# A change to a kernel

A Trainium2 kernel in Tile for eight cores. Each change is traced through the code before it is run; then its result is given, and at the end why.

## The reference

~~~python
import numpy as np
import jax
import jax.numpy as jnp
def _softmax(x, axis=-1):
    return jax.nn.softmax(x, axis=axis)
def _gelu(x):
    return jax.nn.gelu(x, approximate=True)
def _silu(x):
    return jax.nn.silu(x)
def _sigmoid(x):
    return jax.nn.sigmoid(x)
def _layernorm(x, axis=-1, eps=1e-05):
    m = jnp.mean(x, axis=axis, keepdims=True)
    v = jnp.var(x, axis=axis, keepdims=True)
    return (x - m) / jnp.sqrt(v + eps)
def _scatter_add(tgt, idx, src, axis=0):
    return tgt.at[idx].add(src)
def _segment_sum(src, seg, n):
    return jax.ops.segment_sum(src, seg, n)
kernel_name = 'mk_seq_preln_d1_jaxref_r4_1837bf'
def setup_float32(seed: int=0):
    np.random.seed(seed)
    _w = jnp.asarray
    def _L0_attn_setup():
        import jax, jax.numpy as jnp
        import numpy as np
        MAX_WAVELENGTH = 10000.0
        NEG_INF = -1000000000.0
        def apply_rope(x):
            S, D = (x.shape[1], x.shape[-1])
            inv_freq = 1.0 / MAX_WAVELENGTH ** (jnp.arange(0, D, 2, dtype=jnp.float32) / D)
            t = jnp.arange(S, dtype=jnp.float32)[:, None] * inv_freq[None, :]
            emb = jnp.concatenate([t, t], axis=-1)
            cos = jnp.cos(emb)[None, :, None, :].astype(x.dtype)
            sin = jnp.sin(emb)[None, :, None, :].astype(x.dtype)
            x1, x2 = jnp.split(x, 2, axis=-1)
            rotated = jnp.concatenate([-x2, x1], axis=-1)
            return x * cos + rotated * sin
        key = jax.random.key(0)
        k1, k2, k3 = jax.random.split(key, 3)
        B, S, dim = (2, 512, 256)
        x = jax.random.normal(k1, (B, S, dim), dtype=jnp.float32)
        w_qkv = jax.random.normal(k2, (dim, 3 * dim), dtype=jnp.float32) * dim ** (-0.5)
        w_proj = jax.random.normal(k3, (dim, dim), dtype=jnp.float32) * dim ** (-0.5)
        b_proj = jnp.zeros((dim,), dtype=jnp.float32)
        return {'x': x, 'w_qkv': w_qkv, 'w_proj': w_proj, 'b_proj': b_proj}
    _L0_attn_in = _L0_attn_setup()
    def _L0_ffn_setup():
        import jax, jax.numpy as jnp
        import numpy as np
        INPUT_SIZE = 256
        OUTPUT_SIZE = 256
        key = jax.random.key(0)
        kx, kt, kp, ktn, kpn = jax.random.split(key, 5)
        x = jax.random.normal(kx, (8, 512, INPUT_SIZE), dtype=jnp.float32)
        theta = jax.random.normal(kt, (INPUT_SIZE, OUTPUT_SIZE), dtype=jnp.float32) * 0.02
        phi = jax.random.normal(kp, (INPUT_SIZE, OUTPUT_SIZE), dtype=jnp.float32) * 0.02
        theta_noise = jax.random.normal(ktn, (INPUT_SIZE, OUTPUT_SIZE), dtype=jnp.float32) * 0.01
        phi_noise = jax.random.normal(kpn, (INPUT_SIZE, OUTPUT_SIZE), dtype=jnp.float32) * 0.01
        return {'x': x, 'theta': theta, 'phi': phi, 'theta_noise': theta_noise, 'phi_noise': phi_noise}
    _L0_ffn_in = _L0_ffn_setup()
    _d = {'L0_attn_x': _L0_attn_in['x'], 'L0_attn_w_qkv': _L0_attn_in['w_qkv'], 'L0_attn_w_proj': _L0_attn_in['w_proj'], 'L0_attn_b_proj': _L0_attn_in['b_proj'], 'L0_ffn_theta': _L0_ffn_in['theta'], 'L0_ffn_phi': _L0_ffn_in['phi'], 'L0_ffn_theta_noise': _L0_ffn_in['theta_noise'], 'L0_ffn_phi_noise': _L0_ffn_in['phi_noise']}
    _x0 = _d['L0_attn_x']
    _d['L0_attn_x'] = jax.random.normal(jax.random.fold_in(jax.random.key(0), 1), (4, 2048, 256), dtype=_x0.dtype)
    del _x0
    return _d
def reference_float32(L0_attn_x, L0_attn_w_qkv, L0_attn_w_proj, L0_attn_b_proj, L0_ffn_theta, L0_ffn_phi, L0_ffn_theta_noise, L0_ffn_phi_noise):
    def _L0_attn_ref(x, w_qkv, w_proj, b_proj):
        import jax, jax.numpy as jnp
        import numpy as np
        MAX_WAVELENGTH = 10000.0
        NEG_INF = -1000000000.0
        def apply_rope(x):
            S, D = (x.shape[1], x.shape[-1])
            inv_freq = 1.0 / MAX_WAVELENGTH ** (jnp.arange(0, D, 2, dtype=jnp.float32) / D)
            t = jnp.arange(S, dtype=jnp.float32)[:, None] * inv_freq[None, :]
            emb = jnp.concatenate([t, t], axis=-1)
            cos = jnp.cos(emb)[None, :, None, :].astype(x.dtype)
            sin = jnp.sin(emb)[None, :, None, :].astype(x.dtype)
            x1, x2 = jnp.split(x, 2, axis=-1)
            rotated = jnp.concatenate([-x2, x1], axis=-1)
            return x * cos + rotated * sin
        B, S, dim = x.shape
        heads = 16
        head_dim = dim // heads
        scale = head_dim ** (-0.5)
        qkv = x @ w_qkv
        qkv = qkv.reshape(B, S, 3, heads, head_dim)
        Q, K, V = (qkv[:, :, 0], qkv[:, :, 1], qkv[:, :, 2])
        Q = apply_rope(Q)
        K = apply_rope(K)
        attn = jnp.einsum('bqhd,bkhd->bhqk', Q, K) * scale
        causal = jnp.tril(jnp.ones((S, S), dtype=bool))[None, None]
        attn = jnp.where(causal, attn, jnp.asarray(NEG_INF, attn.dtype))
        attn = jax.nn.softmax(attn, axis=-1)
        out = jnp.einsum('bhqk,bkhd->bqhd', attn, V).reshape(B, S, dim)
        return out @ w_proj + b_proj
    def _L0_ffn_ref(x, theta, phi, theta_noise, phi_noise):
        import jax, jax.numpy as jnp
        import numpy as np
        INPUT_SIZE = 256
        OUTPUT_SIZE = 256
        real = jnp.einsum('bti,io->bto', x, jnp.cos(theta + theta_noise))
        imag = jnp.einsum('bti,io->bto', x, jnp.sin(phi + phi_noise))
        return jnp.sqrt(real * real + imag * imag)
    x = L0_attn_x
    x = x + _L0_attn_ref(_layernorm(x, axis=-1), L0_attn_w_qkv, L0_attn_w_proj, L0_attn_b_proj)
    x = x + _L0_ffn_ref(_layernorm(x, axis=-1), L0_ffn_theta, L0_ffn_phi, L0_ffn_theta_noise, L0_ffn_phi_noise)
    return x
_drawn_inputs = setup_float32
def setup_float32(seed=0):
    import zlib
    import numpy as np
    out = dict(_drawn_inputs(seed))
    spreads = {'L0_attn_b_proj': (0.0, 0.1)}
    factors = {'L0_ffn_theta': 8.0, 'L0_ffn_theta_noise': 8.0}
    for name, (base, spread) in spreads.items():
        noise = np.random.default_rng([zlib.crc32(name.encode()), seed]).standard_normal(out[name].shape)
        drawn = base * np.exp(spread * noise) if base else spread * noise
        out[name] = jnp.asarray(drawn.astype(out[name].dtype))
    for name, factor in factors.items():
        out[name] = (out[name] * factor).astype(out[name].dtype)
    return out
def setup_inputs():
    return {k: jnp.asarray(v).astype(jnp.bfloat16) for k, v in setup_float32(0).items()}
def reference(**inputs):
    out = reference_float32(**{k: v.astype(jnp.float32) for k, v in inputs.items()})
    return jax.tree.map(lambda v: v.astype(jnp.bfloat16), out)
~~~

## The kernel

This version passes the check below. Parts that the changes do not touch are left out, as marked.

~~~python
from contextlib import ExitStack
import numpy as np
import concourse.bass as bass
from concourse import mybir
from concourse.replica_groups import get_cc_xor_peer_info
FP32 = mybir.dt.float32
BF16 = mybir.dt.bfloat16
I32 = mybir.dt.int32
ACT = mybir.ActivationFunctionType
ALU = mybir.AluOpType
ENG = mybir.EngineType
S = 2048
D = 256
H = 16
HD = 16
NCH = 4
TWO_PI = 6.283185307179586
SUM_LO = 1e-20
SUM_HI = 1e20
def input_shard_spec():
    return {"L0_attn_x": (("core_a", "core_b"), None, None)}
def _tables():
# ... lines 23 to 26 left out
    ext = np.tile(np.concatenate([np.cos(ang), np.sin(ang)], 0), (4, 1)).astype(bf)
# ... lines 28 to 36 left out
    bc = np.zeros((128, 4, 128))
# ... lines 38 to 41 left out
    sel = np.zeros((128, 128))
# ... lines 43 to 47 left out
def kernel(tc, ins, outs):
# ... lines 49 to 69 left out
    ):
        stack.enter_context(tc.manual_schedule(engines={ENG.Activation, ENG.PE, ENG.DVE, ENG.Pool}))
        xs = [cst.tile([128, 4, D], BF16, name=f"xs{c}") for c in range(NCH)]
        rope = [cst.tile([128, 512], BF16, name=f"rope{c}") for c in range(NCH)]
        ropeq = [cst.tile([128, 256], BF16, name=f"ropeq{c}") for c in range(NCH)]
        early_sb = cst.tile([128, 256], BF16, name="early_sb")
        late_sb = cst.tile([128, 1152], BF16, name="late_sb")
        ident, ssum = early_sb[:, 0:128], early_sb[:, 128:256]
        gat = lambda g: late_sb[:, g * 128 : g * 128 + 128]
        bcm = lambda g: late_sb[:, 512 + g * 128 : 640 + g * 128]
        sel = late_sb[:, 1024:1152]
        mask = cst.tile([128, 64], BF16, name="mask")
        mask2 = cst.tile([128, 2, 512], BF16, name="mask2")
        w_sb = cst.tile([128, 2, 3 * D], BF16, name="w_sb")
        wp_sb = cst.tile([128, 4, D], BF16, name="wp_sb")
        b_sb = cst.tile([1, D], BF16, name="b_sb")
        onec = cst.tile([128, 1], BF16, name="onec")
        nc.vector.memset(onec[:], 1.0)
        ones = cst.tile([1, 128], BF16, name="ones")
        nc.vector.memset(ones[:], 1.0)
        th = cst.tile([128, 4, 2, D], BF16, name="th")
        xown = cst.tile([128, 8, D], BF16, name="xown")
        zero = cst.tile([128, 512], BF16, name="zero")
        nc.vector.memset(zero[:], 0.0)
        mhalf = cst.tile([128, 4], FP32, name="mhalf")
# ... lines 95 to 97 left out
        def load_x(c, n=1):
            w = 4 // n
            for i in range(n):
                nc.sync.dma_start(
                    out=xs[c][:, i * w : i * w + w, :], in_=xv[:, 4 * c + i * w : 4 * c + i * w + w, :]
                )
        def load_rope(c):
            nc.sync.dma_start(out=rope[c][:], in_=rope_d[:, c * 512 : c * 512 + 512])
            nc.sync.dma_start(
                out=ropeq[c][:],
                in_=own_d[bass.ds(par, 1), :, c * 256 : c * 256 + 256].rearrange("q p n -> (q p) n"),
            )
        def load_x0(eng, i):
            eng.dma_start(out=xs[0][:, 2 * i : 2 * i + 2, :], in_=xv[:, 2 * i : 2 * i + 2, :])
        load_x0(nc.sync, 0)
# ... lines 113 to 132 left out
        warm = sps.tile([128, 2, 512], FP32, name="s")
        for i in range(10):
            nc.tensor.matmul(warm[:, i % 2, :], lhsT=zero[:, 0:128], rhs=zero[:], start=True, stop=True)
        wext = cst.tile([128, 2, 32, 32], BF16, name="wext")
        def expand_w():
            for kt in range(2):
                wv = w_sb[:, kt, 0:512].rearrange("p (h d) -> p h d", d=16)
                nc.vector.tensor_copy(wext[:, kt, :, 0:16], wv)
                nc.vector.tensor_copy(wext[:, kt, :, 24:32], wv[:, :, 0:8])
                nc.vector.tensor_scalar(wext[:, kt, :, 16:24], wv[:, :, 8:16], -1.0, None, ALU.mult)
        def wx(kind, kt, g):
            return wext[:, kt, 16 * kind + 4 * g : 16 * kind + 4 * g + 4, :].rearrange("p h d -> p (h d)")
        cs = cst.tile([128, 2, 2, D], BF16, name="cs")
        tf = wk.tile([128, 2, 512], FP32, name="tf", bufs=1)
        tn = wk.tile([128, 2, 512], I32, name="tn", bufs=1)
        half = wk.tile([128, 512], FP32, name="half", bufs=1)
        ang = {}
        def angle_sum():
            ang["ps"] = ps = sps.tile([128, 2, 512], FP32, name="s")
            for k in range(2):
                for j in range(2):
                    nc.tensor.matmul(
                        ps[:, k, :],
                        lhsT=ident,
                        rhs=th[:, 2 * k + j, :, :].rearrange("p a n -> p (a n)"),
                        start=j == 0,
                        stop=j == 1,
                    )
        def angle_round(k):
            nc.scalar.activation(tn[:, k], ang["ps"][:, k, :], ACT.Copy, scale=1.0 / TWO_PI)
        def angle_wrap(k):
            nc.vector.scalar_tensor_tensor(tf[:, k], tn[:, k], -TWO_PI, ang["ps"][:, k, :], ALU.mult, ALU.add)
        def angle_sin():
            nc.scalar.activation(half[:], tf[:, 0], ACT.Sin, scale=0.5)
            nc.scalar.activation(cs[:, :, 1, :], tf[:, 1].rearrange("p (a n) -> p a n", a=2), ACT.Sin)
        def angle_cos():
            h2 = half[:].rearrange("p (a n) -> p a n", a=2)
            nc.vector.scalar_tensor_tensor(cs[:, :, 0, :], h2, 2.0, h2, ALU.mult, ALU.mult)
        def load_late_weights():
            nc.gpsimd.memset(wp_sb[:], 0.0)
            for h in range(4):
                nc.gpsimd.dma_start(
                    out=wp_sb[32 * h : 32 * h + 16, :, :],
                    in_=wproj.rearrange("(g h d) n -> h d g n", g=4, h=4)[h],
                )
            nc.gpsimd.dma_start(out=b_sb[:], in_=bproj.rearrange("(o n) -> o n", o=1))
        xnT = [cst.tile([128, 2, 512], BF16, name=f"xnT{c}") for c in range(NCH)]
        kx = [cst.tile([128, 4, 512], BF16, name=f"kx{c}") for c in range(NCH)]
        qx = [cst.tile([128, 4, 256], BF16, name=f"qx{c}") for c in range(NCH)]
        vx = [cst.tile([128, 4, H, 32], BF16, name=f"vx{c}") for c in range(NCH)]
        rbuf = cst.tile([128, 4, 8, 2, D], BF16, name="rbuf")
        def ln_stats(src, n, tag):
            st = wk.tile([128, n, 6], FP32, name=f"st{tag}")
            mv = wk.tile([128, n, 2], FP32, name=f"mv{tag}")
            for i in range(n):
                nc.vector.bn_stats(st[:, i, :], src(i))
            for i in range(n):
                nc.vector.bn_aggr(mv[:, i, :], st[:, i, :])
            rs = wk.tile([128, n], FP32, name=f"rs{tag}")
            nc.gpsimd.tensor_scalar(rs[:], mv[:, :, 1], 1e-5, None, ALU.add)
            nc.gpsimd.tensor_tensor(rs[:], rs[:], mhalf[:, 0:n], ALU.pow)
            return mv, rs
        def sbank(dt=FP32):
            return sps.tile([128, 2, 512] if dt == FP32 else [128, 2, 1024], dt, name="s")
        turn = [0]
        def bank(early, dt=FP32):
            turn[0] += 1
            if early and turn[0] % 2:
                return sbank(dt)[:, 0, :]
            return bgps.tile([128, 512] if dt == FP32 else [128, 1024], dt, name="bg")[:]
        def prep_tasks(c, early):
            xn = wk.tile([128, 4, D], BF16, name="xn")
            qe = wk.tile([128, 4, 256], BF16, name="qe")
            sv = {}
            def stats():
                sv["s"] = ln_stats(lambda i: xs[c][:, i, :], 4, "a")
            def apply():
                mv, rs = sv["s"]
                for i in range(4):
                    eng = nc.vector if c == 0 or (c == 1 and i < 2) else nc.gpsimd
                    eng.tensor_scalar(
                        xn[:, i, :], xs[c][:, i, :], mv[:, i, 0:1], rs[:, i : i + 1], ALU.subtract, ALU.mult
                    )
            def vinit():
                nc.gpsimd.memset(vx[c][:, :, :, 17:32], 0.0)
                nc.gpsimd.memset(vx[c][:, :, :, 16:17], 1.0)
            def tr():
                tp = bank(early, BF16).rearrange("p (a t n) -> p a t n", a=2, t=4)
                for dt in range(2):
                    for t in range(4):
                        nc.tensor.transpose(tp[:, dt, t, :], xn[:, t, dt * 128 : dt * 128 + 128], ident)
                nc.vector.tensor_copy(xnT[c][:].rearrange("p a n -> p (a n)"), tp.rearrange("p a t n -> p (a t n)"))
            def k(g):
                kp = bank(early)
                for dt in range(2):
                    nc.tensor.matmul(kp, lhsT=wx(1, dt, g), rhs=xnT[c][:, dt, :], start=dt == 0, stop=dt == 1)
                nc.vector.tensor_mul(kx[c][:, g, :], kp, rope[c][:])
# ... lines 230 to 245 left out
            def q2(gp):
# ... lines 247 to 257 left out
                else:
                    nc.vector.tensor_copy(dst, qs)
            def v(tp):
                vp = bank(early)
                for t in range(2):
# ... lines 263 to 274 left out
        ob = {}
        on = {}
        acc2 = accps.tile([128, 2, 256], FP32, name="acc")
        def attn_steps(c, g):
# ... lines 279 to 287 left out
            if g == 0:
                ob[c] = wk.tile([128, 4, 256], BF16, name="ob")
            for step in steps:
                width = step[-1][2] + step[-1][1]
                pts = []
                def score(hp, step=step, width=width, pts=pts):
                    if True:
# ... lines 295 to 306 left out
                        pt = ptp.tile([128, 2, 512], BF16, name="pt")
                        nc.scalar.activation(pt[:, :, 0:width], sp[:, :, 0:width], ACT.Exp, scale=0.25)
                        pts.append(pt)
                def maskit(step=step, pts=pts):
                    for pt in pts:
                        if step[0][0] == 4 * c:
                            p2 = pt[:].rearrange("p h (s n) -> p h s n", s=2)[:, :, :, 0:64]
                            nc.vector.tensor_tensor(
                                p2, p2, mask[:].unsqueeze(1).unsqueeze(1).broadcast_to([128, 2, 2, 64]), ALU.mult
                            )
                            p1 = pt[:, :, 448:512]
                            nc.vector.tensor_tensor(p1, p1, mask[:].unsqueeze(1).broadcast_to([128, 2, 64]), ALU.mult)
                        elif step[0][0] == 4 * c + 2:
                            p1 = pt[:, :, 0:64]
                            meng.tensor_tensor(p1, p1, mask[:].unsqueeze(1).broadcast_to([128, 2, 64]), ALU.mult)
                def value(step=step, pts=pts, seen=seen):
                    acc = acc2[:, g % 2, :]
                    for i, (kb, w, col) in enumerate(step):
                        for h in range(4):
                            nc.tensor.matmul(
                                acc[32 * h : 32 * h + 32, 256 - w : 256],
                                lhsT=vx[kb // 4][:, kb % 4, 4 * g + h, :],
# ... lines 329 to 331 left out
                                tile_position=(0, 32 * h),
                                skip_group_check=True,
                            )
                    if seen + len(step) == nseg:
                        if c == NCH - 1 and g == 3:
                            for t in range(2):
                                nc.vector.tensor_copy(
                                    ob[c][:, g, t * 128 : t * 128 + 128], acc[:, t * 128 : t * 128 + 128]
                                )
                        else:
                            nc.vector.tensor_copy(ob[c][:, g, :], acc)
                res.append((score, maskit, value))
                seen += len(step)
            return res
        okay = cst.tile([128, 256], BF16, name="okay")
        nc.gpsimd.memset(okay[:], 1.0)
        def check_sums(rec):
            n = rec.shape[0]
            ok = okay[0:n, :]
            for lim, op in ((1.0 / SUM_HI, ALU.is_ge), (1.0 / SUM_LO, ALU.is_le)):
                eq = wk.tile([128, 256], BF16, name="eq")
                nc.gpsimd.tensor_scalar(eq[0:n, :], rec, lim, None, op)
                nc.gpsimd.tensor_tensor(ok, ok, eq[0:n, :], ALU.mult)
        flag = cst.tile([1, 16], I32, name="flag")
        nc.gpsimd.memset(flag[:], 0)
        flags = cst.tile([1, 8, 16], I32, name="flags")
        nc.gpsimd.memset(flags[:], 0)
        idle = cst.tile([1, 16], BF16, name="idle")
        idles = cst.tile([1, 8, 16], BF16, name="idles")
        nc.gpsimd.memset(idles[:], 0.0)
        anyflag = cst.tile([1, 1], I32, name="anyflag")
        us = {}
        def unsafe_min():
            us["red"] = red = wk.tile([128, 1], BF16, name="red")
            nc.vector.tensor_reduce(red[:], okay[:], mybir.AxisListType.X, ALU.min)
        def unsafe_count():
            us["cnt"] = cnt = bank(False)[0:1, 0:1]
            nc.tensor.matmul(cnt, lhsT=us["red"][:], rhs=onec[:], start=True, stop=True)
        def unsafe_flag():
            nc.vector.tensor_scalar(flag[:, 0:1], us["cnt"], 127.5, None, ALU.is_lt)
        def share_flag():
            cc = col["cc"]
            cc.remote_dma_broadcast_einops(flags[:], flag[:], remote_sem=cc.sems[-1], repeat="R p f -> S p R f")
            cc.wait_inc(cc.sems[-1], 16, acquire=[flags[:]])
        def any_flag():
            nc.vector.tensor_reduce(anyflag[:], flags[:, :, 0], mybir.AxisListType.X, ALU.max)
        def redo(c, t):
            acc = wk.tile([128, 4, 128], BF16, name="redo_o", bufs=1)
            sc = wk.tile([128, 2048], FP32, name="redo_s", bufs=1)
            pr = wk.tile([128, 2048], BF16, name="tn", bufs=1)
            neg = wk.tile([128, 512], FP32, name="half", bufs=1)
            nk = 512 * c + 512
            nc.vector.tensor_scalar(neg[:], mask2[:, t, :], -1.0, 1e30, ALU.add, ALU.mult)
            for g in range(4):
                for h in range(4):
                    r0 = 32 * h
                    for j in range(c + 1):
                        sp = bank(False)
                        nc.tensor.matmul(
                            sp,
                            lhsT=qx[c][r0 : r0 + 32, g, t * 128 : t * 128 + 128],
                            rhs=kx[j][r0 : r0 + 32, g, :],
                            start=True,
                            stop=True,
                            tile_position=(r0, 0),
                        )
                        dst = sc[:, j * 512 : j * 512 + 512]
                        if j < c:
                            nc.vector.tensor_copy(dst, sp)
                        else:
                            nc.vector.tensor_mul(dst, sp, mask2[:, t, :])
                            nc.vector.tensor_add(dst, dst, neg[:])
                    mx = wk.tile([128, 1], FP32, name="redo_x")
                    nc.vector.tensor_reduce(mx[:], sc[:, 0:nk], mybir.AxisListType.X, ALU.max)
                    nc.vector.tensor_scalar(mx[:], mx[:], -0.25, None, ALU.mult)
                    ls = wk.tile([128, 1], FP32, name="redo_l")
                    nc.scalar.activation(
                        pr[:, 0:nk], sc[:, 0:nk], ACT.Exp, bias=mx[:, 0:1], scale=0.25, accum_out=ls[:]
                    )
                    nc.vector.reciprocal(ls[:], ls[:])
                    nc.vector.tensor_scalar(pr[:, 0:nk], pr[:, 0:nk], ls[:, 0:1], None, ALU.mult)
                    op = bank(False)
                    for j in range(c + 1):
                        tp = sbank(BF16)[:, 0, 0:512]
                        for b in range(4):
                            col = j * 512 + b * 128
                            nc.tensor.transpose(tp[:, b * 128 : b * 128 + 128], pr[:, col : col + 128], ident)
                        pT = wk.tile([128, 512], BF16, name="redo_t")
                        nc.vector.tensor_copy(pT[:], tp)
                        for b in range(4):
                            nc.tensor.matmul(
                                op[r0 : r0 + 32, 0:128],
                                lhsT=vx[j][:, b, 4 * g + h, :],
                                rhs=pT[:, b * 128 : b * 128 + 128],
                                start=j == 0 and b == 0,
                                stop=j == c and b == 3,
                                tile_position=(0, r0),
                            )
                    nc.vector.tensor_copy(acc[r0 : r0 + 32, g, :], op[r0 : r0 + 32, 0:128])
            again = finish(c, t, acc)
            for k in ("proj", "center", "flip", "ffn", "total", "root", "close"):
                again[k]()
        def fallback():
            val = nc.values_load(anyflag[0:1, 0:1], min_val=0, max_val=1)
            with tc.If(val != 0, preferred_fallthrough_block=False):
                cc = col["cc"]
                nc.gpsimd.memset(rbuf[0:1].rearrange("p b t q d -> p (b t q) d")[:, :, 0:1], 0.0)
                nc.gpsimd.tensor_copy(idle[:], rbuf[0:1, 0, 0, 0, 0:16])
                cc.remote_dma_broadcast_einops(idles[:], idle[:], remote_sem=cc.sems[4], repeat="R p f -> S p R f")
                cc.wait_inc(cc.sems[4], 16, acquire=[idles[:]], block_collective=True)
                nc.gpsimd.tensor_copy(rbuf[0:1, 0, :, 0, 0:1], idles[0:1, :, 0:1])
                for c in range(NCH):
                    for t in range(2):
                        redo(c, t)
                send(3, range(8))
        def norm(c, gs):
            st = {}
            def n1():
                lp = bank(False)
                for g in gs:
                    nc.tensor.matmul(
                        lp[:, 0:256], lhsT=gat(g), rhs=ob[c][:, g, :], start=g == gs[0], stop=g == gs[-1]
                    )
                st["rec"] = rec = wk.tile([128, 256], BF16, name="rec")
                if len(gs) < 4:
                    nc.gpsimd.memset(rec[:], 0.0)
                with nc.allow_low_precision("bf16 like the probabilities"):
                    for t in range(2):
                        sl = (slice(0, 32 * len(gs)), slice(t * 128, t * 128 + 128))
                        nc.vector.reciprocal(rec[sl], lp[sl])
                check_sums(rec[0 : 32 * len(gs), :])
            def n2(gp):
                if gp[0] == 0:
                    on[c] = wk.tile([128, 4, 256], BF16, name="on")
                bp = bank(False)
                for i, g in enumerate(gp):
                    nc.tensor.matmul(bp[:, i * 256 : i * 256 + 256], lhsT=bcm(g), rhs=st["rec"][:], start=True, stop=True)
                n = len(gp)
                nc.vector.tensor_mul(
                    on[c][:, gp[0] : gp[0] + n, :],
                    bp[:, 0 : 256 * n].rearrange("p (g n) -> p g n", g=n),
                    ob[c][:, gp[0] : gp[0] + n, :],
                )
            return n1, n2
        def finish(c, t, again=None):
            st = {}
            tail = c == NCH - 1 and again is None
            tt = 2 * c + t
            def proj(gs=range(4)):
                if gs[0] == 0:
                    st["pp"] = (sbank()[:, t, :] if tail else bank(False))[:, 0:256]
                    nc.tensor.matmul(st["pp"], lhsT=ones[:], rhs=b_sb[:], start=True, stop=False)
                for g in gs:
                    nc.tensor.matmul(
                        st["pp"],
                        lhsT=on[c][:, g, t * 128 : t * 128 + 128] if again is None else again[:, g, :],
                        rhs=wp_sb[:, g, :],
                        start=False,
                        stop=g == 3,
                    )
            def center():
                st["x1"] = x1 = wk.tile([128, D], FP32, name=f"x1{t}")
                nc.vector.tensor_add(x1[:], st["pp"], xown[:, tt, :])
                bs = wk.tile([128, 6], FP32, name=f"bs{t}")
                mv = wk.tile([128, 2], FP32, name=f"mw{t}")
                nc.vector.bn_stats(bs[:], x1[:])
                nc.vector.bn_aggr(mv[:], bs[:])
                st["xc"] = xc = wk.tile([128, D], BF16, name=f"xc{t}")
                nc.vector.tensor_scalar(xc[:], x1[:], mv[:, 0:1], None, ALU.subtract)
                st["rs"] = rs = wk.tile([128, 1], FP32, name=f"rt{t}")
                nc.gpsimd.tensor_scalar(rs[:], mv[:, 1:2], 1e-5, None, ALU.add)
                nc.gpsimd.tensor_tensor(rs[:], rs[:], mhalf[:, 0:1], ALU.pow)
            def flip():
                tp = (sbank(BF16)[:, t, :] if tail else bank(False, BF16))[:, 0:256]
                for dt in range(2):
                    nc.tensor.transpose(tp[:, dt * 128 : dt * 128 + 128], st["xc"][:, dt * 128 : dt * 128 + 128], ident)
                st["xT"] = wk.tile([128, 2, 128], BF16, name=f"xT{t}")
                nc.vector.tensor_copy(st["xT"][:].rearrange("p a n -> p (a n)"), tp)
            def ffn():
                fp = sbank()[:, t, :] if tail else bank(False)
                for dt in range(2):
                    nc.tensor.matmul(
                        fp,
                        lhsT=st["xT"][:, dt, :],
                        rhs=cs[:, dt].rearrange("p a n -> p (a n)"),
                        start=dt == 0,
                        stop=dt == 1,
                    )
                st["sq"] = sq = wk.tile([128, 512], FP32, name=f"sq{t}", bufs=1)
                if tail:
                    nc.scalar.activation(sq[:], fp, ACT.Square)
                else:
                    f = wk.tile([128, 512], FP32, name="f", bufs=1)
                    nc.vector.tensor_copy(f[:], fp)
                    nc.gpsimd.tensor_tensor(sq[:], f[:], f[:], ALU.mult)
            def total():
                st["v"] = v = wk.tile([128, D], FP32, name=f"v{t}", bufs=1)
                nc.vector.scalar_tensor_tensor(
                    v[:], st["sq"][:, 0:256], 1e-30, st["sq"][:, 256:512], ALU.max, ALU.add
                )
            def root():
                v = st["v"]
                if tail:
                    nc.scalar.activation(v[:], v[:], ACT.Sqrt)
                else:
                    nc.scalar.activation(v[:], v[:], ACT.Ln)
                    nc.scalar.activation(v[:], v[:], ACT.Exp, scale=0.5)
            def close():
                nc.vector.scalar_tensor_tensor(
                    rbuf[:, 0, tt, 0, :], st["v"][:], st["rs"][:, 0:1], st["x1"][:], ALU.mult, ALU.add
                )
            return dict(proj=proj, center=center, flip=flip, ffn=ffn, total=total, root=root, close=close)
        ov = out.rearrange("b (t r q) d -> r b t (q d)", q=2, r=128)
        col = {}
        def rbuf_init():
            nc.sync.dma_start(
                out=rbuf[:].rearrange("p b t q d -> p (b t) (q d)"), in_=zero[:].unsqueeze(1).broadcast_to([128, 32, 512])
            )
        def open_collective():
            col["cc"] = stack.enter_context(
                tc.collective(replica_groups=[list(range(8))], shared_outs=[rbuf[:], flags[:], idles[:]], sems=6)
            )
        n_inc = 0
        for r in range(1, 8):
            n_inc += bin(get_cc_xor_peer_info(r, r).peer_dma_mask).count("1")
        def send(i, ts):
            cc = col["cc"]
            for arm in tc.SwitchCoreId([ENG.Pool]):
                r = arm.logical % 8
                if r == 0:
                    if i == 0:
                        cc.wait_entry_barrier(synchronizes=[rbuf[:], flags[:], idles[:]])
                    cc.wait_inc(cc.sems[i], n_inc * len(ts), acquire=[rbuf[:, :, ts[0] : ts[-1] + 1]])
                else:
                    to = get_cc_xor_peer_info(arm.logical, r, node_id_4=arm.node_id_4)
                    for t in ts:
                        cc.remote_dma(
                            rbuf[:, r // 2, t, r % 2, :],
                            rbuf[:, 0, t, 0, :],
                            remote_sem=cc.sems[i],
                            pid=to.peer_pid,
                            routing_id=to.peer_routing_id,
                            dma_engine_mask=to.peer_dma_mask,
                        )
            for b in range(4):
                nc.sync.dma_start(
                    out=ov[:, b, ts[0] : ts[-1] + 1, :],
                    in_=rbuf[:, b, ts[0] : ts[-1] + 1].rearrange("p t q d -> p t (q d)"),
                )
        P = [prep_tasks(c, c < 2) for c in range(NCH)]
        F = [[finish(c, t) for t in range(2)] for c in range(NCH)]
        P[0]["stats"]()
        expand_w()
        P[0]["apply"]()
        load_late_weights()
        for c in range(NCH):
            P[c]["vinit"]()
        angle_sum()
# ... lines 590 to 600 left out
        N = {c: norm(c, [0, 1, 2, 3]) for c in range(3)}
        N3 = norm(3, [0, 1, 2])
        def fin(c, key):
            for t in range(2):
                F[c][t][key]()
        def f1(c, t):
            F[c][t]["proj"]()
            F[c][t]["center"]()
        plan = {
            0: {
# ... lines 611 to 635 left out
            2: {
# ... lines 637 to 640 left out
                4: [(P[2], "q1", 1)],
                5: [(F[0][0], "flip")],
                6: [(P[2], "k", 1)],
                7: [(P[2], "q2", 1)],
                8: [(F[0][1], "flip")],
                9: [(N[1][0],)],
                10: [(N[1][1], [0, 1])],
                11: [(N[1][1], [2, 3])],
                12: [(F[0][0], "ffn")],
                13: [(P[2], "k", 2), (P[3], "stats")],
                14: [(F[0][1], "ffn"), (P[3], "apply")],
                15: [(P[2], "k", 3)],
                16: [(fin, 0, "total")],
                17: [(f1, 1, 0)],
                18: [(fin, 0, "root")],
                19: [(P[3], "tr")],
                20: [(f1, 1, 1), (fin, 0, "close")],
                21: [(P[3], "q1", 0), (open_collective,)],
                22: [(P[3], "k", 0)],
                23: [(P[3], "q2", 0)],
            },
            3: {
                0: [(P[3], "v", 0)],
                1: [(F[1][0], "flip")],
                2: [(P[3], "v", 1)],
                3: [(F[1][1], "flip")],
                4: [(P[3], "q1", 1)],
                5: [(F[1][0], "ffn")],
                6: [(P[3], "k", 1)],
                7: [(P[3], "q2", 1)],
                8: [(F[1][1], "ffn")],
                9: [(N[2][0],)],
                10: [(N[2][1], [0, 1])],
                11: [(N[2][1], [2, 3]), (fin, 1, "total")],
                12: [(P[3], "k", 2)],
                13: [(fin, 1, "root")],
                14: [(P[3], "k", 3)],
                15: [(fin, 1, "close"), (send, 0, range(4))],
                17: [(f1, 2, 0)],
                18: [(f1, 2, 1)],
                19: [(F[2][0], "flip")],
                20: [(F[2][1], "flip")],
                21: [(F[2][0], "ffn")],
                22: [(F[2][1], "ffn")],
                25: [(fin, 2, "total")],
                26: [(N3[0],)],
                27: [(N3[1], [0, 1]), (fin, 2, "root")],
                28: [(N3[1], [2])],
                29: [(fin, 2, "close"), (send, 1, range(4, 6))],
            },
        }
        flow = []
        for c in range(NCH):
            i = 0
            for g in range(4):
# ... lines 696 to 698 left out
        for i, (step, tasks) in enumerate(flow):
            step[0](0)
            step[0](1)
            for f in tasks:
                if isinstance(f[0], dict):
                    f[0][f[1]](*f[2:])
                else:
                    f[0](*f[1:])
            if i >= 1:
                flow[i - 1][0][1]()
            if i >= 2:
                flow[i - 2][0][2]()
        T = F[3]
        for t in range(2):
            T[t]["proj"](range(3))
        flow[-2][0][2]()
        flow[-1][0][1]()
        flow[-1][0][2]()
        lp = sbank()
        rec = wk.tile([128, 256], FP32, name="rec3")
        for t in range(2):
            sl = slice(t * 128, t * 128 + 128)
            nc.tensor.matmul(lp[:, t, 0:128], lhsT=sel, rhs=ob[3][:, 3, sl], start=True, stop=True)
            nc.scalar.activation(rec[:, sl], lp[:, t, 0:128], ACT.Ln)
            nc.scalar.activation(rec[:, sl], rec[:, sl], ACT.Exp, scale=-1.0)
            nc.vector.tensor_mul(on[3][:, 3, sl], ob[3][:, 3, sl], rec[:, sl])
            T[t]["proj"](range(3, 4))
        check_sums(rec[:])
        nc.scalar.preload_act_table_set("sqrt_and_others")
        fin(3, "center")
        fin(3, "flip")
        unsafe_min()
        fin(3, "ffn")
        unsafe_count()
        unsafe_flag()
        share_flag()
        for k in ("total", "root"):
            fin(3, k)
        for t in range(2):
            T[t]["close"]()
        send(2, [6, 7])
        any_flag()
        fallback()
~~~

## The check

Each version is built for the chip and then run in the instruction-level simulator with its race detector on. The run must end, and the outputs must be finite and agree with the reference within bounds. A version can fail by a data race, a semaphore race, a deadlock, NaN or inf, wrong values, a read of memory that it has not written, or a refusal by the build. The simulator fills memory that was never written with NaN and refuses most reads of bytes that still belong to an earlier tile. Tile gives a tile its slot at its first write; tiles of one tag take their slots in the order in which the code first writes them, while other ready work may be reordered; a deadlock over slots is found when the kernel is built.

## Change 1, to the kernel above

~~~diff
--- before.py
+++ after.py
@@ -364,11 +364,16 @@
         def unsafe_min():
             us["red"] = red = wk.tile([128, 1], BF16, name="red")
             nc.vector.tensor_reduce(red[:], okay[:], mybir.AxisListType.X, ALU.min)
-        def unsafe_count():
-            us["cnt"] = cnt = bank(False)[0:1, 0:1]
+        def unsafe_last(sums):
+            lim = wk.tile([128, 256], FP32, name="lim", bufs=1)
+            eq = wk.tile([128, 256], BF16, name="eq")
+            num = wk.tile([128, 1], FP32, name="num", bufs=1)
+            nc.vector.tensor_scalar(lim[:], sums, SUM_LO, SUM_HI, ALU.max, ALU.min)
+            nc.vector.scalar_tensor_tensor(eq[:], lim[:], 1.0, sums, ALU.mult, ALU.is_equal, accum_out=num[:])
+            nc.vector.scalar_tensor_tensor(us["red"][:], num[:], 255.5, us["red"][:], ALU.is_ge, ALU.mult)
+        def unsafe_flag(cnt):
             nc.tensor.matmul(cnt, lhsT=us["red"][:], rhs=onec[:], start=True, stop=True)
-        def unsafe_flag():
-            nc.vector.tensor_scalar(flag[:, 0:1], us["cnt"], 127.5, None, ALU.is_lt)
+            nc.vector.tensor_scalar(flag[:, 0:1], cnt, 127.5, None, ALU.is_lt)
         def share_flag():
             cc = col["cc"]
             cc.remote_dma_broadcast_einops(flags[:], flag[:], remote_sem=cc.sems[-1], repeat="R p f -> S p R f")
@@ -437,13 +442,13 @@
                 cc = col["cc"]
                 nc.gpsimd.memset(rbuf[0:1].rearrange("p b t q d -> p (b t q) d")[:, :, 0:1], 0.0)
                 nc.gpsimd.tensor_copy(idle[:], rbuf[0:1, 0, 0, 0, 0:16])
-                cc.remote_dma_broadcast_einops(idles[:], idle[:], remote_sem=cc.sems[4], repeat="R p f -> S p R f")
-                cc.wait_inc(cc.sems[4], 16, acquire=[idles[:]], block_collective=True)
+                cc.remote_dma_broadcast_einops(idles[:], idle[:], remote_sem=cc.sems[5], repeat="R p f -> S p R f")
+                cc.wait_inc(cc.sems[5], 16, acquire=[idles[:]], block_collective=True)
                 nc.gpsimd.tensor_copy(rbuf[0:1, 0, :, 0, 0:1], idles[0:1, :, 0:1])
                 for c in range(NCH):
                     for t in range(2):
                         redo(c, t)
-                send(3, range(8))
+                send(4, range(8))
         def norm(c, gs):
             st = {}
             def n1():
@@ -475,11 +480,10 @@
             return n1, n2
         def finish(c, t, again=None):
             st = {}
-            tail = c == NCH - 1 and again is None
             tt = 2 * c + t
             def proj(gs=range(4)):
                 if gs[0] == 0:
-                    st["pp"] = (sbank()[:, t, :] if tail else bank(False))[:, 0:256]
+                    st["pp"] = bank(False)[:, 0:256]
                     nc.tensor.matmul(st["pp"], lhsT=ones[:], rhs=b_sb[:], start=True, stop=False)
                 for g in gs:
                     nc.tensor.matmul(
@@ -502,13 +506,13 @@
                 nc.gpsimd.tensor_scalar(rs[:], mv[:, 1:2], 1e-5, None, ALU.add)
                 nc.gpsimd.tensor_tensor(rs[:], rs[:], mhalf[:, 0:1], ALU.pow)
             def flip():
-                tp = (sbank(BF16)[:, t, :] if tail else bank(False, BF16))[:, 0:256]
+                tp = bank(False, BF16)[:, 0:256]
                 for dt in range(2):
                     nc.tensor.transpose(tp[:, dt * 128 : dt * 128 + 128], st["xc"][:, dt * 128 : dt * 128 + 128], ident)
                 st["xT"] = wk.tile([128, 2, 128], BF16, name=f"xT{t}")
                 nc.vector.tensor_copy(st["xT"][:].rearrange("p a n -> p (a n)"), tp)
             def ffn():
-                fp = sbank()[:, t, :] if tail else bank(False)
+                fp = bank(False)
                 for dt in range(2):
                     nc.tensor.matmul(
                         fp,
@@ -518,12 +522,9 @@
                         stop=dt == 1,
                     )
                 st["sq"] = sq = wk.tile([128, 512], FP32, name=f"sq{t}", bufs=1)
-                if tail:
-                    nc.scalar.activation(sq[:], fp, ACT.Square)
-                else:
-                    f = wk.tile([128, 512], FP32, name="f", bufs=1)
-                    nc.vector.tensor_copy(f[:], fp)
-                    nc.gpsimd.tensor_tensor(sq[:], f[:], f[:], ALU.mult)
+                f = wk.tile([128, 512], FP32, name="f", bufs=1)
+                nc.vector.tensor_copy(f[:], fp)
+                nc.gpsimd.tensor_tensor(sq[:], f[:], f[:], ALU.mult)
             def total():
                 st["v"] = v = wk.tile([128, D], FP32, name=f"v{t}", bufs=1)
                 nc.vector.scalar_tensor_tensor(
@@ -531,16 +532,109 @@
                 )
             def root():
                 v = st["v"]
-                if tail:
-                    nc.scalar.activation(v[:], v[:], ACT.Sqrt)
-                else:
-                    nc.scalar.activation(v[:], v[:], ACT.Ln)
-                    nc.scalar.activation(v[:], v[:], ACT.Exp, scale=0.5)
+                nc.scalar.activation(v[:], v[:], ACT.Ln)
+                nc.scalar.activation(v[:], v[:], ACT.Exp, scale=0.5)
             def close():
                 nc.vector.scalar_tensor_tensor(
                     rbuf[:, 0, tt, 0, :], st["v"][:], st["rs"][:, 0:1], st["x1"][:], ALU.mult, ALU.add
                 )
             return dict(proj=proj, center=center, flip=flip, ffn=ffn, total=total, root=root, close=close)
+        wpc = cst.tile([128, 4, D], BF16, name="wpc")
+        bc = cst.tile([1, D], BF16, name="bc")
+        xc = cst.tile([128, 2, D], BF16, name="xc_own")
+        def center_weights():
+            ws = wk.tile([128, 4], FP32, name="ws", bufs=1)
+            nc.vector.tensor_reduce(ws[:], wp_sb[:], mybir.AxisListType.X, ALU.add)
+            nc.vector.tensor_scalar(ws[:], ws[:], 1.0 / D, None, ALU.mult)
+            for g in range(4):
+                nc.gpsimd.tensor_scalar(wpc[:, g, :], wp_sb[:, g, :], ws[:, g : g + 1], None, ALU.subtract)
+            bs = wk.tile([1, 1], FP32, name="bsum", bufs=1)
+            nc.vector.tensor_reduce(bs[:], b_sb[:], mybir.AxisListType.X, ALU.add)
+            nc.vector.tensor_scalar(bs[:], bs[:], 1.0 / D, None, ALU.mult)
+            nc.gpsimd.tensor_scalar(bc[:], b_sb[:], bs[:, 0:1], None, ALU.subtract)
+        def center_own():
+            st = wk.tile([128, 2, 6], FP32, name="st_own", bufs=1)
+            mv = wk.tile([128, 2, 2], FP32, name="mv_own", bufs=1)
+            for t in range(2):
+                nc.vector.bn_stats(st[:, t, :], xown[:, 6 + t, :])
+                nc.vector.bn_aggr(mv[:, t, :], st[:, t, :])
+                nc.gpsimd.tensor_scalar(xc[:, t, :], xown[:, 6 + t, :], mv[:, t, 0:1], None, ALU.subtract)
+        class Tail:
+            def __init__(self):
+                self.st = [{}, {}]
+            def flipped(self, t, gs):
+                if gs[0] == 0:
+                    if t == 0:
+                        self.pT = bank(False).rearrange("p (t a n) -> p t a n", t=2, a=2)
+                    for dt in range(2):
+                        dst = self.pT[:, t, dt, :]
+                        sl = slice(dt * 128, dt * 128 + 128)
+                        nc.tensor.matmul(dst, lhsT=bc[:, sl], rhs=ones[:], start=True, stop=False, skip_group_check=True)
+                        nc.tensor.matmul(
+                            dst, lhsT=xc[:, t, sl], rhs=ident, start=False, stop=False, skip_group_check=True
+                        )
+                for dt in range(2):
+                    for g in gs:
+                        nc.tensor.matmul(
+                            self.pT[:, t, dt, :],
+                            lhsT=wpc[:, g, dt * 128 : dt * 128 + 128],
+                            rhs=on[3][:, g, t * 128 : t * 128 + 128],
+                            start=False,
+                            stop=g == 3,
+                            skip_group_check=True,
+                        )
+            def direct(self, t, gs):
+                dst = self.pp[t]
+                if gs[0] == 0:
+                    nc.tensor.matmul(dst, lhsT=ones[:], rhs=b_sb[:], start=True, stop=False, skip_group_check=True)
+                    nc.tensor.matmul(
+                        dst, lhsT=ident, rhs=xown[:, 6 + t, :], start=False, stop=False, skip_group_check=True
+                    )
+                for g in gs:
+                    nc.tensor.matmul(
+                        dst,
+                        lhsT=on[3][:, g, t * 128 : t * 128 + 128],
+                        rhs=wp_sb[:, g, :],
+                        start=False,
+                        stop=g == 3,
+                        skip_group_check=True,
+                    )
+            def spread(self, t):
+                bs = wk.tile([128, 6], FP32, name=f"bs{t}")
+                mv = wk.tile([128, 2], FP32, name=f"mw{t}")
+                nc.vector.bn_stats(bs[:], self.pp[t])
+                nc.vector.bn_aggr(mv[:], bs[:])
+                self.st[t]["rs"] = rs = wk.tile([128, 1], FP32, name=f"rt{t}")
+                nc.gpsimd.tensor_scalar(rs[:], mv[:, 1:2], 1e-5, None, ALU.add)
+                nc.gpsimd.tensor_tensor(rs[:], rs[:], mhalf[:, 0:1], ALU.pow)
+            def evac(self, t):
+                self.st[t]["xT"] = xT = wk.tile([128, 2, 128], BF16, name=f"xT{t}")
+                nc.vector.tensor_copy(xT[:], self.pT[:, t])
+            def ffn(self, t):
+                fp = self.fp[:, t, :]
+                for dt in range(2):
+                    nc.tensor.matmul(
+                        fp,
+                        lhsT=self.st[t]["xT"][:, dt, :],
+                        rhs=cs[:, dt].rearrange("p a n -> p (a n)"),
+                        start=dt == 0,
+                        stop=dt == 1,
+                    )
+            def square(self, t):
+                self.st[t]["sq"] = sq = wk.tile([128, 512], FP32, name=f"sq{t}", bufs=1)
+                nc.scalar.activation(sq[:], self.fp[:, t, :], ACT.Square)
+            def total(self, t):
+                sq = self.st[t]["sq"]
+                self.st[t]["v"] = v = wk.tile([128, D], FP32, name=f"v{t}", bufs=1)
+                nc.vector.scalar_tensor_tensor(v[:], sq[:, 0:256], 1e-30, sq[:, 256:512], ALU.max, ALU.add)
+            def root(self, t):
+                v = self.st[t]["v"]
+                nc.scalar.activation(v[:], v[:], ACT.Sqrt)
+            def close(self, t):
+                nc.vector.scalar_tensor_tensor(
+                    rbuf[:, 0, 6 + t, 0, :], self.st[t]["v"][:], self.st[t]["rs"][:, 0:1], self.pp[t], ALU.mult, ALU.add
+                )
+        T = Tail()
         ov = out.rearrange("b (t r q) d -> r b t (q d)", q=2, r=128)
         col = {}
         def rbuf_init():
@@ -549,12 +643,12 @@
             )
         def open_collective():
             col["cc"] = stack.enter_context(
-                tc.collective(replica_groups=[list(range(8))], shared_outs=[rbuf[:], flags[:], idles[:]], sems=6)
+                tc.collective(replica_groups=[list(range(8))], shared_outs=[rbuf[:], flags[:], idles[:]], sems=7)
             )
         n_inc = 0
         for r in range(1, 8):
             n_inc += bin(get_cc_xor_peer_info(r, r).peer_dma_mask).count("1")
-        def send(i, ts):
+        def send(i, ts, engs=(nc.sync,)):
             cc = col["cc"]
             for arm in tc.SwitchCoreId([ENG.Pool]):
                 r = arm.logical % 8
@@ -573,13 +667,11 @@
                             routing_id=to.peer_routing_id,
                             dma_engine_mask=to.peer_dma_mask,
                         )
-            for b in range(4):
-                nc.sync.dma_start(
-                    out=ov[:, b, ts[0] : ts[-1] + 1, :],
-                    in_=rbuf[:, b, ts[0] : ts[-1] + 1].rearrange("p t q d -> p t (q d)"),
-                )
+            for t in ts:
+                eng = engs[t % len(engs)]
+                eng.dma_start(out=ov[:, :, t, :], in_=rbuf[:, :, t].rearrange("p b q d -> p b (q d)"))
         P = [prep_tasks(c, c < 2) for c in range(NCH)]
-        F = [[finish(c, t) for t in range(2)] for c in range(NCH)]
+        F = [[finish(c, t) for t in range(2)] for c in range(NCH - 1)]
         P[0]["stats"]()
         expand_w()
         P[0]["apply"]()
@@ -672,8 +764,8 @@
                 9: [(N[2][0],)],
                 10: [(N[2][1], [0, 1])],
                 11: [(N[2][1], [2, 3]), (fin, 1, "total")],
-                12: [(P[3], "k", 2)],
-                13: [(fin, 1, "root")],
+                12: [(P[3], "k", 2), (center_weights,)],
+                13: [(fin, 1, "root"), (center_own,)],
                 14: [(P[3], "k", 3)],
                 15: [(fin, 1, "close"), (send, 0, range(4))],
                 17: [(f1, 2, 0)],
@@ -687,6 +779,8 @@
                 27: [(N3[1], [0, 1]), (fin, 2, "root")],
                 28: [(N3[1], [2])],
                 29: [(fin, 2, "close"), (send, 1, range(4, 6))],
+                30: [(T.flipped, 0, range(3))],
+                31: [(T.flipped, 1, range(3)), (unsafe_min,)],
             },
         }
         flow = []
@@ -708,34 +802,49 @@
                 flow[i - 1][0][1]()
             if i >= 2:
                 flow[i - 2][0][2]()
-        T = F[3]
-        for t in range(2):
-            T[t]["proj"](range(3))
+        T.pp = [acc2[:, 0, :], None]
+        T.direct(0, range(3))
         flow[-2][0][2]()
         flow[-1][0][1]()
         flow[-1][0][2]()
         lp = sbank()
+        T.fp = sbank()
+        T.pp[1] = lp[:, 1, 0:256]
+        sums = lp[:, 0, 0:256]
         rec = wk.tile([128, 256], FP32, name="rec3")
+        tok = [slice(t * 128, t * 128 + 128) for t in range(2)]
         for t in range(2):
-            sl = slice(t * 128, t * 128 + 128)
-            nc.tensor.matmul(lp[:, t, 0:128], lhsT=sel, rhs=ob[3][:, 3, sl], start=True, stop=True)
-            nc.scalar.activation(rec[:, sl], lp[:, t, 0:128], ACT.Ln)
-            nc.scalar.activation(rec[:, sl], rec[:, sl], ACT.Exp, scale=-1.0)
-            nc.vector.tensor_mul(on[3][:, 3, sl], ob[3][:, 3, sl], rec[:, sl])
-            T[t]["proj"](range(3, 4))
-        check_sums(rec[:])
+            nc.tensor.matmul(sums[:, tok[t]], lhsT=sel, rhs=ob[3][:, 3, tok[t]], start=True, stop=True)
+        T.direct(1, range(3))
+        for t in range(2):
+            nc.scalar.activation(rec[:, tok[t]], sums[:, tok[t]], ACT.Ln)
+        for t in range(2):
+            nc.scalar.activation(rec[:, tok[t]], rec[:, tok[t]], ACT.Exp, scale=-1.0)
         nc.scalar.preload_act_table_set("sqrt_and_others")
-        fin(3, "center")
-        fin(3, "flip")
-        unsafe_min()
-        fin(3, "ffn")
-        unsafe_count()
-        unsafe_flag()
+        for t in range(2):
+            nc.vector.tensor_mul(on[3][:, 3, tok[t]], ob[3][:, 3, tok[t]], rec[:, tok[t]])
+        for t in range(2):
+            T.flipped(t, [3])
+        T.direct(0, [3])
+        T.evac(0)
+        T.ffn(0)
+        T.evac(1)
+        T.direct(1, [3])
+        T.ffn(1)
+        for t in range(2):
+            T.spread(t)
+        for t in range(2):
+            T.square(t)
+        unsafe_last(sums)
+        T.total(0)
+        T.root(0)
+        T.total(1)
+        T.root(1)
+        T.close(0)
+        T.close(1)
+        unsafe_flag(lp[0:1, 0, 256:257])
+        send(2, [6])
+        send(3, [7], (nc.scalar,))
         share_flag()
-        for k in ("total", "root"):
-            fin(3, k)
-        for t in range(2):
-            T[t]["close"]()
-        send(2, [6, 7])
         any_flag()
         fallback()
~~~

### Trace

1. The hunks, in order.
 - Unsafe helpers: `unsafe_last(sums)` adds tags `lim` and `num` and reuses `eq`; `unsafe_flag(cnt)` now contains the count matmul.
 - `fallback`: semaphores 4 and 3 become 5 and 4.
 - `finish`: the `tail` branches go.
 - New constants `wpc`, `bc`, `xc_own`; `center_weights`, `center_own`; class `Tail` with PSUM views `pT` (one `bg` bank), `pp`, `fp`.
 - `sems=7`; `send` issues one DMA per t and takes `engs`.
 - `F` shrinks to three chunks; the plan gains tasks at steps 12, 13, 30 and 31.
 - The tail is rewritten: `T.pp[0]` is `acc2[:, 0, :]`; `lp` and `T.fp` are both `sbank()`; two sends (2 and 3).

2. Operands of `unsafe_last`. The first op reads `sums` from PSUM. The second reads `lim` (SBUF) and `sums` (PSUM), so VectorE has one PSUM input, which is legal. `num` is FP32 and counts up to 256, and 255.5 separates a full row from a short one. `us["red"]` is written by `unsafe_min` at plan step 31, before its use. The last `check_sums` that feeds `okay` is in `N3[0]` at step 26. Whether the builder takes `accum_out` here cannot be read from the printed lines, and the Trainium skill does not say. No fault is shown.

3. Semaphores. Indices are now: sends 0, 1, 2, 3, fallback send 4, idle 5, and `sems[-1]` is 6. That is seven distinct indices under `sems=7`. `send(2, [6])` and `send(3, [7], ...)` each wait for `n_inc * 1`, matching one `remote_dma` per peer each. The entry barrier stays in `i == 0`. No two streams share a semaphore, so this closes.

4. New constants. `wpc`, `bc` and `xc` are written at plan steps 12 and 13 of chunk 3, and the first read is in `T.flipped` at step 30. `wp_sb` and `b_sb` come from `load_late_weights()`, called before the flow. GpSimd operands there are all SBUF. Nothing is read unwritten. `center_own` reads `xown`, whose load is in lines left out, but `center` in `finish` already reads it.

5. Slots. `pT` takes a `bg` slot at step 30. In the printed plan no `bank` call follows until the fallback, by which time both `evac` calls are issued. `lp` and `T.fp` need two live `s` slots after the last `score`; the pool depth is left out. No cycle shows.

6. `flipped` in PSUM: do its groups survive each other? `pT` is `bank(False)` viewed as `(t a n)` with 2 × 2 × 128 FP32, 512 columns × 4 bytes = 2048 bytes, exactly one bank. Every output covers 128 partitions, so all four quadrants. The Trainium skill's PSUM page states that a first matmul clears the written bits of the whole 2 KiB bank over the quadrants it writes, and that a later matmul without the flag overwrites where the bit is clear.

7. Trip by hand, `flipped(0, range(3))` at step 30. dt=0: `start=True` into columns 0–127 sets their bits; the `xc` matmul adds. dt=1: `start=True` into columns 128–255 clears the bits of columns 0–127 too, then `xc` adds to 128–255. Then the second loop, dt=0, g=0, `start=False`: the bits of columns 0–127 are clear, so the product overwrites bias plus `xc`. g=1 and g=2 add. For dt=1 the bits are set, so all three add.

8. `flipped(1, range(3))` at step 31. Its start into columns 256–383 clears every bit in the bank, including t=0's two groups. Its start into columns 384–511 then clears 256–383 after `xc` went there. g=0 overwrites 256–383, while 384–511 accumulates properly.

9. `T.flipped(t, [3])` in the tail. For t=0 both dt column ranges still have clear bits, so g=3's product replaces everything: bias, centred x and heads 0–11 are gone. For t=1, columns 256–383 lack bias and `xc`; 384–511 is complete. `skip_group_check=True` changes no bits. The values stay finite.

10. Is the damage large enough? `evac` copies these to `xT` and `ffn` multiplies by `cs`, whose cosine half has entries near 1. For t=1 only half of the centred channels survive, so their sum no longer cancels: 128 terms of about unit size leave a sum around 11 in `real`, where the true value is near half a unit. For t=0 the FFN input loses nearly all of x. `close` adds this to the output of token tiles 6 and 7 on every core, so the error is far above bf16 rounding.

11. `T.direct(0, range(3))` against head group 3. `acc2` is `[128, 2, 256]` FP32, also one bank. `T.pp[0]` is half 0, and `value` for g=3 accumulates in half 1. The call comes before `flow[-2][0][2]()` and `flow[-1][0][2]()`, while chunk 3, g=3 is still open. Its `start=True` over 128 partitions clears half 1's bits, so the next value matmul without a start overwrites the partial sums in its columns. The start flags of `value` are in left-out lines 329–331, so this is a second probable corruption, not the basis of the finding.

12. Could the second fault give infinity through `Ln` of zero sums? Only if an overwritten column ended with no live key. The printed masks pair 64 queries with a 128-key block, which suggests that each query keeps at least its own key, though the step list is left out. Wrong finite values are more likely.

13. `direct(1)` and the flag. `lp[:, 0]` and `lp[:, 1]` are separate 2 KiB banks, so `pp[1]` and `sums` do not clear each other. The two starts in `sums` are single matmuls that nothing accumulates on. The count at `lp[0:1, 0, 256:257]` comes after `sums` was read, and clears bits, not data. `fp[:, t, :]` uses one bank per t. These close.

14. Output DMAs. `rbuf[:, :, t]` viewed as `p b (q d)` and `ov[:, :, t, :]` are both 128 × 4 × 512, with partitions leading in SBUF. SP and ACT may both issue plain DMAs. Outside the fallback they write disjoint t, so no overlap appears there.

15. Weighing. The shared-bank starts in `flipped` follow from PE program order and occur on every schedule. They raise no error, and no NaN is implied. Nothing earlier in the printed lines shows a refusal, a cycle or a race. The forecast is a run that ends with finite but wrong values in token tiles 6 and 7, with the `acc2` overlap probably adding to it.

Verdict before the run: it gives wrong values (chance of passing: 4 in 100).

### Result

The version gave wrong values.

~~~text
AssertionError: relative error 1.711754e-01 > 2e-2
assert 0.17117537260453905 < 0.02
~~~

## Trying a fix

Steps 7 to 9 found the fault: later starts in the `pT` bank discard `flipped` sums, so 0.171 exceeds 2e-2. Only the bank's first matmul should start. Step 11's likely twin in `acc2` needs `T.direct(0, range(3))` after the last `value` call.

~~~diff
--- before.py
+++ after.py
@@ -570,5 +570,12 @@
                         dst = self.pT[:, t, dt, :]
                         sl = slice(dt * 128, dt * 128 + 128)
-                        nc.tensor.matmul(dst, lhsT=bc[:, sl], rhs=ones[:], start=True, stop=False, skip_group_check=True)
+                        nc.tensor.matmul(
+                            dst,
+                            lhsT=bc[:, sl],
+                            rhs=ones[:],
+                            start=t == 0 and dt == 0,
+                            stop=False,
+                            skip_group_check=True,
+                        )
                         nc.tensor.matmul(
                             dst, lhsT=xc[:, t, sl], rhs=ident, start=False, stop=False, skip_group_check=True
@@ -804,8 +811,8 @@
                 flow[i - 2][0][2]()
         T.pp = [acc2[:, 0, :], None]
-        T.direct(0, range(3))
         flow[-2][0][2]()
         flow[-1][0][1]()
         flow[-1][0][2]()
+        T.direct(0, range(3))
         lp = sbank()
         T.fp = sbank()
~~~

One start clears the whole `pT` bank; each other group first meets clear bits, overwrites, then accumulates. In `acc2` the moved start follows the last `value` matmul, and nothing starts in that bank afterwards. No tile, slot or semaphore is added. The remaining risk is a second numerical fault in the new tail, such as the centred weights or the sum check, which the large error could have hidden; that risk looks small. Chance of passing: 88 in 100.

The patched version passed the check.

The patched version passes, which confirms that the two hunks together suffice; neither was run alone, nor was the patched version on a chip. The first cures the `pT` fault at its source. The second rests on the left-out start flags of `value`, as its "likely" admits, and gives up the change's early place for `T.direct(0, range(3))`, ahead of the last two `value` calls. A bank of its own for `T.pp[0]` might keep that place.

## Why change 1 failed

The rule is on the Trainium skill's PSUM page: a flagged first matmul clears the written bits of its whole bank over the quadrants it writes, so a second group may open there with that flag only once the first has ended. Before the change the tail's `proj` and `ffn` groups each had a bank of their own through `sbank()[:, t, :]`, and none of them shared `acc2`.

On a chip, by that page's measurements, such a fault would also give wrong numbers and no error.

The trace in hindsight. The forecast of finite, wrong values was right. Steps 6 to 9 decided it. Step 11's second fault is plausible, but the patch mended both places at once, so its share of the error is not known. Step 5 left the `s` slots open; the run reached the comparison, so no build deadlock arose, and the same run shows that the builder takes the `accum_out` of step 2. Step 12's question about infinity is settled by the finite result. Step 10 is false about `cs`: `angle_cos` stores twice the squared sine of half the angle, which is one minus the cosine and mostly near 0 here, so no sum of about 11 arises. Its conclusion holds all the same, since the FFN input of tile 6 loses the bias, the centred x and heads 0–11.

To carry over. When several accumulation groups are packed into one PSUM bank on the same quadrants, list every `start=True` in issue order and check that no group in that bank is still open; `skip_group_check=True` leaves the written bits as they are.
